# A change to a kernel

A Trainium2 kernel in raw Bass. Each change is traced through the code before it is run; then its result is given, and at the end why.

## The inputs

The reference program's inputs, by name, type and shape:

~~~text
x: float32 [32, 56, 128]
ctx_768: float32 [32, 1500, 96]
g_xattn: float32 [4]
g_ffn: float32 [4]
L0_xattn_Wq: float32 [128, 128]
L0_xattn_bq: float32 [128]
L0_xattn_Wk: float32 [96, 128]
L0_xattn_bk: float32 [128]
L0_xattn_Wv: float32 [96, 128]
L0_xattn_bv: float32 [128]
L0_xattn_Wo: float32 [128, 128]
L0_xattn_bo: float32 [128]
L0_xattn_ln_gamma: float32 [128]
L0_xattn_ln_beta: float32 [128]
L0_ffn_gate_w: float32 [128, 64]
L0_ffn_gate_b: float32 [64]
L0_ffn_w1: float32 [64, 128, 512]
L0_ffn_b1: float32 [64, 512]
L0_ffn_w2: float32 [64, 512, 128]
L0_ffn_b2: float32 [64, 128]
L1_xattn_Wq: float32 [128, 1024]
L1_xattn_Wk: float32 [96, 1024]
L1_xattn_Wv: float32 [96, 1024]
L1_xattn_Wo: float32 [1024, 128]
L1_xattn_bo: float32 [128]
L1_ffn_router_w: float32 [128, 16]
L1_ffn_wg_r: float32 [16, 128, 32]
L1_ffn_wu_r: float32 [16, 128, 32]
L1_ffn_wd_r: float32 [16, 32, 128]
L1_ffn_wg_s: float32 [2, 128, 64]
L1_ffn_wu_s: float32 [2, 128, 64]
L1_ffn_wd_s: float32 [2, 64, 128]
L2_xattn_W_d2v: float32 [128, 96]
L2_xattn_b_d2v: float32 [128]
L2_xattn_W_img: float32 [128, 128]
L2_xattn_b_img: float32 [128]
L2_xattn_W_txt: float32 [128, 128]
L2_xattn_b_txt: float32 [128]
L2_xattn_W_att0: float32 [64, 128]
L2_xattn_b_att0: float32 [64]
L2_xattn_W_att1: float32 [64, 128]
L2_xattn_b_att1: float32 [64]
L2_xattn_W_f1: float32 [512, 256]
L2_xattn_b_f1: float32 [512]
L2_xattn_W_f2: float32 [128, 512]
L2_xattn_b_f2: float32 [128]
L2_ffn_gate_w: float32 [128, 8]
L2_ffn_sw_gate: float32 [128, 128]
L2_ffn_sw_up: float32 [128, 128]
L2_ffn_sw_down: float32 [128, 128]
L2_ffn_ew_gate: float32 [8, 128, 128]
L2_ffn_ew_up: float32 [8, 128, 128]
L2_ffn_ew_down: float32 [8, 128, 128]
L3_xattn_Wq: float32 [128, 128]
L3_xattn_bq: float32 [128]
L3_xattn_Wk: float32 [96, 128]
L3_xattn_bk: float32 [128]
L3_xattn_Wv: float32 [96, 128]
L3_xattn_bv: float32 [128]
L3_xattn_Wo: float32 [128, 128]
L3_xattn_bo: float32 [128]
L3_ffn_w1: float32 [512, 128]
L3_ffn_b1: float32 [512]
L3_ffn_w2: float32 [128, 512]
L3_ffn_b2: float32 [128]
~~~

## The kernel

This version passes the check below. Parts that the changes do not touch are left out, as marked.

~~~python
from contextlib import ExitStack
import numpy as np
import concourse.bass as bass
from concourse import mybir
F32 = mybir.dt.float32
F32R = mybir.dt.float32r
BF16 = mybir.dt.bfloat16
I16 = mybir.dt.int16
I32 = mybir.dt.int32
U32 = mybir.dt.uint32
ALU = mybir.AluOpType
ACT = mybir.ActivationFunctionType
AX = mybir.AxisListType
B, NQ, D = 32, 56, 128
NK, DC = 1500, 96
T = B * NQ
CH = 448
NCH = T // CH
TT = 112
NT = T // TT
H = 16
HQ = H * NQ
# ... lines 23 to 25 left out
KT, KP = 12, 125
KA = DC + 1
# ... lines 28 to 31 left out
class Signal:
    def __init__(self, nc, name):
        self.sem = nc.alloc_semaphore(name)
        self.base = 0
    def at(self, n):
        return self.base + n
class Core:
    def __init__(self, nc, ctx, d, out):
        self.nc, self.ctx, self.d, self.out = nc, ctx, d, out
        self.ps = ctx.enter_context(nc.psum_tensor("ps", [128, 8, 512], F32))
# ... lines 42 to 55 left out
    def sig(self, name):
        s = Signal(self.nc, f"{name}_{self.part}")
        self.signals.append(s)
        return s
    def new_signals(self, later=False):
        nc, old = self.nc, self.signals
        if later:
            self.done += old
        elif old:
            with nc.Block() as block:
                @block.gpsimd
                def _(pool):
                    nc.clear_and_free_semaphores([s.sem for s in old])
# ... lines 69 to 76 stand in the diff
        self.squared = self.sig("squared")
        self.var_ready = self.sig("var_ready")
        self.std_ready = self.sig("std_ready")
        self.inverse_ready = self.sig("inverse_ready")
        self.inverse_spread = self.sig("inverse_spread")
    def linker(self, eng, which):
        s = self.step[which]
        def link(ins):
            ins.then_inc(s.sem, 1)
            s.base += 1
            eng.wait_ge(s.sem, s.base)
# ... lines 88 to 92 left out
def v(core, name, p=128):
    n = VECS.index(name)
    return core.vec[0:p, n:n + 1]
def start_up(core):
    nc, d = core.nc, core.d
    loaded, g_in = core.sig("loaded"), core.sb("g_in", [128, 8])
    consts, zeroed = core.sig("consts"), core.sig("zeroed")
    with nc.Block() as block:
# ... lines 101 to 116 left out
        def _(pool):
            nc.gpsimd.memset(core.ident[:, :], 0.0).then_inc(zeroed.sem, 1)
            pool.wait_ge(zeroed.sem, 1)
            nc.gpsimd.affine_select(out=core.ident[:, :], in_=core.ident[:, :], compare_op=ALU.not_equal,
                                    fill=1.0, base=0, pattern=[[-1, 128]],
# ... lines 122 to 124 left out
            for j in range(2):
                nc.gpsimd.affine_select(out=core.sum_row[:, j, :].rearrange("p (g c) -> p g c", c=32),
                                        in_=core.sum_row[:, j, :].rearrange("p (g c) -> p g c", c=32),
                                        compare_op=ALU.not_equal, fill=1.0, base=-((DH + 1) * j + DH),
                                        pattern=[[-32, 4], [0, 32]],
                                        channel_multiplier=1).then_inc(consts.sem, 1)
def layer_norm(core, src, dst, tag, finish=None, loads=None, gated=None, aside=None, fills=None, room=None):
    nc, ps = core.nc, core.ps
# ... lines 133 to 136 left out
    done, core.done = core.done, []
    with ExitStack() as ctx:
# ... lines 139 to 144 left out
        with nc.Block() as block:
            if loads:
                @block.sync
                def _(sp):
                    loads(sp)
# ... lines 150 to 157 left out
            def _(pe):
                for c in range(NCH):
                    if gated:
                        pe.wait_ge(added.sem, added.at(c + 1))
                    nc.tensor.matmul(ps[:, c, 0:CH], core.J[:, :], src[:, columns(c)],
                                     start=True, stop=True).then_inc(mean.sem, 1)
                for c in range(NCH):
# ... lines 165 to 170 left out
                for c in range(NCH):
# ... lines 172 to 179 left out
            def _(act):
# ... lines 181 to 183 left out
                for c in range(NCH):
# ... lines 185 to 187 left out
                nc.scalar.activation(sd[:, :], ps[0:TT, 4, 0:NT], ACT.Sqrt, bias=core.eps[0:TT, :]).then_inc(std.sem, 1)
            @block.vector
            def _(dve):
# ... lines 191 to 198 left out
                for c in range(NCH):
# ... lines 200 to 206 left out
                dve.wait_ge(cen.sem, cen.at(NCH))
# ... lines 208 to 219 left out
def context_statistics(core, rk, amax, csum):
    nc, d = core.nc, core.d
    with ExitStack() as ctx:
# ... lines 223 to 225 left out
        half = core.sb("cs_half", [KP, 2, KT, D // 2], F32, ctx)
# ... lines 227 to 233 left out
        with nc.Block() as block:
# ... lines 235 to 245 left out
            def _(pool):
                nc.gpsimd.memset(ct[DC:KA, :, :], 1.0).then_inc(ones_row.sem, 1)
                pool.sem_inc(halved.sem, 2)
# ... lines 249 to 255 left out
            def _(pe):
                pe.sem_inc(projected.sem, CS)
# ... lines 258 to 269 left out
            def _(act):
                act.sem_inc(squared.sem, 2)
                act.sem_inc(summed.sem, CS)
                act.wait_ge(ones_row.sem, 1)
                with act.Fori(0, B // CS) as i:
                    for s in range(CS):
                        act.wait_ge(ct_in[s].sem, 16 * i + 16)
                        act.wait_ge(summed.sem, CS * i + s + CS)
                        nc.scalar.activation(junk[:, :], ct[:, s, :], ACT.Copy,
                                             accum_out=csum[:, bass.ds(CS * i + s, 1)]).then_inc(summed.sem, 1)
# ... lines 280 to 287 left out
            def _(dve):
                link = core.linker(dve, "dve")
                dve.sem_inc(reduced.sem, 2)
                dve.sem_inc(maxed.sem, CS)
# ... lines 292 to 305 left out
def l2_norm_queries(core, qp, qn):
    nc, d = core.nc, core.d
    w_in = core.sig("l2q_w_in")
    mm1, qpd, sqd, mm2, nrm, inverted, spread = (core.sig(f"l2q_{n}") for n in (
        "mm", "qp", "sq", "sum", "norm", "inverted", "spread"))
    with ExitStack() as ctx:
# ... lines 312 to 316 left out
        with nc.Block() as block:
# ... lines 318 to 321 left out
            def _(pe):
                pe.wait_ge(w_in.sem, 16)
                for c in range(NCH):
                    nc.tensor.matmul(core.ps[:, c, 0:CH], wq[:, :], core.xn[:, c * CH:(c + 1) * CH],
                                     start=True, stop=True).then_inc(mm1.sem, 1)
                for c in range(NCH):
# ... lines 328 to 333 left out
                for c in range(NCH):
# ... lines 335 to 340 left out
            def _(act):
                for c in range(NCH):
                    s = slice(c * CH, (c + 1) * CH)
                    act.wait_ge(qpd.sem, c + 1)
                    nc.scalar.activation(x2[:, s], qp[:, s], ACT.Square).then_inc(sqd.sem, 1)
# ... lines 346 to 348 left out
            def _(dve):
                link = core.linker(dve, "dve")
                for c in range(NCH):
                    dve.wait_ge(mm1.sem, c + 1)
                    nc.vector.tensor_scalar(qp[:, c * CH:(c + 1) * CH], core.ps[:, c, 0:CH],
                                            v(core, "L0_bq"), None, ALU.add).then_inc(qpd.sem, 1)
                dve.wait_ge(qpd.sem, NCH)
# ... lines 356 to 358 left out
                for c in range(NCH):
                    s = slice(c * CH, (c + 1) * CH)
                    dve.wait_ge(spread.sem, c + 1)
                    link(nc.vector.tensor_tensor(qn[:, s], qp[:, s], core.ps[:, c, 0:CH], ALU.mult))
HB = B // 2
NP = HB // 2
QV = H // 4 * NQ
def fold_weights(core, L, M, N, cq, scale, keep_max, dh, values, norm=None):
    nc, d, ps = core.nc, core.d, core.ps
    with ExitStack() as c2:
        w_in, m_mm, m_sb = (core.sig(f"{L}_{n}") for n in ("w_in", "fold_mm", "fold_sb"))
        loads = []
        if N is not None:
            wva = core.sb(f"{L}_wva", [dh, H, KA], F32, c2)
            wo = core.sb(f"{L}_wo", [dh, H, D], F32, c2)
            loads += [(wva[:, :, :], "WvA"), (wo[:, :, :], "Wo")]
        if keep_max:
            wqt = core.sb(f"{L}_wqt", [dh, H, D], F32, c2)
            wka = core.sb(f"{L}_wka", [dh, H, KA], F32, c2)
            bqh = core.sb(f"{L}_bqh", [dh, H], F32, c2)
            loads += [(wqt[:, :, :], "WqT"), (wka[:, :, :], "WkAT"), (bqh[:, :], "bqh")]
        else:
            loads += [(M[:, :, :], "WkBD")]
        if values:
            loads += [(values[0][:, :], "WvE"), (values[1][:, :, :], "WoE")]
        nw = 16 * len(loads)
        def load(sp):
            for dst, name in loads:
# ... lines 387 to 390 left out
        with nc.Block() as block:
            if not norm:
                block.sync(load)
            if N is None and not keep_max:
                return
            @block.tensor
            def _(pe):
                pe.wait_ge(w_in.sem, nw)
                for h in range(H):
                    g, k = h // 4, h % 4
                    mm = nc.tensor.matmul(ps[0:KA, 4 + g, k * D:(k + 1) * D], wva[:, h, :], wo[:, h, :],
                                          start=True, stop=True)
                    if keep_max:
                        mm = nc.tensor.matmul(ps[:, g, k * KA:(k + 1) * KA], wqt[:, h, :], wka[:, h, :],
                                              start=True, stop=True)
                mm.then_inc(m_mm.sem, 1)
                if keep_max:
                    pe.wait_ge(m_sb.sem, 4)
                    for h in range(H):
                        mm = nc.tensor.matmul(ps[0:KA, 0, h:h + 1], wka[:, h, :], bqh[:, h:h + 1],
# ... lines 411 to 413 left out
            def _(dve):
                dve.wait_ge(m_mm.sem, 1)
                if keep_max:
                    for g in range(4):
                        nc.vector.tensor_copy(M[:, 4 * g:4 * g + 4, :].rearrange("p h n -> p (h n)"),
                                              ps[:, g, 0:4 * KA]).then_inc(m_sb.sem, 1)
                for g in range(4):
                    nc.vector.tensor_copy(N[:, 4 * g:4 * g + 4, :].rearrange("p h n -> p (h n)"),
                                          ps[0:KA, 4 + g, :]).then_inc(m_sb.sem, 1)
                if keep_max:
# ... lines 424 to 476 stand in the diff
PAIRS = H // 2
def in_parts(link, nc, parts, rest, src):
    for n, part in enumerate(parts):
        link(nc.vector.tensor_copy(part, src))
        if n < 2:
            link(nc.vector.tensor_tensor(rest, src, part, ALU.subtract))
            src = rest
# ... lines 484 to 489 left out
def attention_normed(core, L, qn, bo, rk, bit, image):
    nc, d, ps = core.nc, core.d, core.ps
    S = {n: core.sig(f"{L}_{n}").sem for n in NORMED_SIGNALS}
    KEYS_AT, VALUES_AT, IMAGE_AT_ = (0, 2, 6), (1, 3, 5, 7), (4, 8, 10)
    PICK_AT, SPREAD_AT, PROJECT_AT = 9, 9, 11
    with ExitStack() as ctx:
# ... lines 496 to 503 left out
        CT = [sb(f"ct{s}", [KA, NK]) for s in range(3)]
        turn, WK, WVE, WOE = sb("turn", [D, D]), sb("wk", [KA, D]), sb("wve", [KA, D]), sb("woe", [128, 4, D])
# ... lines 506 to 521 left out
        def queries(b):
            return QS[b.r % 6][:, 0:HQ].rearrange("p (m j q) -> p m j q", j=2, q=NQ)
# ... lines 524 to 535 left out
        with nc.Block() as block:
            @block.sync
            def _(sp):
                def place_keys(b, part):
                    made = (S["keys_first"], S["keys_second"], S["keys_third"])[part]
                    sp.wait_ge(made, b.lin(3, 3))
# ... lines 542 to 545 left out
                def store_image(b, c):
                    sp.wait_ge(S["img_seen"], b.lin(3, c + 1))
                    sp.dma_start(image.first[b.r:b.r + 1, :, columns(c)]
# ... lines 549 to 580 left out
            def _(pool):
                for t in CT:
                    nc.gpsimd.memset(t[DC:KA, :], 1.0).then_inc(S["ones_row"], 1)
# ... lines 584 to 592 left out
                def place_queries(b):
                    if b.r >= 6:
                        pool.wait_ge(S["scored"], b.lin(12, -60))
                    for u, (_, part) in enumerate(PRODUCTS):
                        for j in range(2):
                            r0 = u + NPROD * DH * j
                            pool.dma_start(queries(b)[r0:r0 + NPROD * DH:NPROD, :, j, :],
# ... lines 600 to 754 left out
            def _(act):
# ... lines 756 to 765 left out
                def copy_sums(b):
# ... lines 767 to 769 left out
                    nc.scalar.activation(UE[:, b.r % 4, :], ps[:, 4, 0:QV], ACT.Copy).then_inc(S["u_copied"], 1)
                def widen(b):
# ... lines 772 to 774 left out
                    for n in range(2):
                        nc.scalar.activation(wide[:, n, :].rearrange("p (c g d) -> p c g d", c=2, g=4),
                                             RC[:, 2 * n:2 * n + 2, :].unsqueeze(3).to_broadcast([2 * NQ, 2, 4, 32]),
                                             ACT.Copy).then_inc(S["sums_widened"], 1)
# ... lines 779 to 805 left out
            def _(dve):
# ... lines 807 to 812 left out
                def copy_values(b, g):
# ... lines 814 to 816 left out
                    nc.vector.tensor_copy(by_head(VS[b.r % 2])[:, 3 * H * g:3 * H * (g + 1), 0:DH],
# ... lines 818 to 831 left out
                def see_image(b, c):
# ... lines 833 to 837 left out
                    nc.vector.tensor_reduce(image.most[:, g:g + 1], image_bank(c), AX.X, ALU.max)
                    nc.vector.tensor_reduce(image.least[:, g:g + 1], image_bank(c), AX.X, ALU.min
# ... lines 840 to 853 left out
                def add_out(b):
                    dve.wait_ge(S["projected"], pair(b) + 1)
                    o = core.OT[:, b.lin(NQ, 0):b.lin(NQ, 2 * NQ)]
                    nc.vector.scalar_tensor_tensor(out=o, in0=ps[:, 5, 0:2 * NQ], scalar=bo, in1=o,
# ... lines 858 to 898 left out
                def chunks(t):
                    return t.rearrange("p (c n) -> p c n", c=NCH)
                in_parts(link, nc, [chunks(t[:, :]) for t in qparts],
                         chunks(P[:, :, :].rearrange("p s n -> p (s n)")), ps[:, 0:NCH, 0:CH])
                dve.wait_ge(S["q_zeroed"], 6)
                dve.sem_inc(S["q_split"], 1)
# ... lines 905 to 918 left out
QT = HQ // 128
CG = (3 * QT + 1) // 2
WIDE = {"raw_in0": 16 * NP, "raw_in1": 16 * NP, "hi_in0": 16 * NP, "hi_in1": 16 * NP,
        "keys_split0": 3 * NP, "keys_split1": 3 * NP, "rows_in0": 16 * NP, "rows_in1": 16 * NP,
        "qb_ready0": NP, "qb_ready1": NP, "ctr_in0": 16 * NP, "ctr_in1": 16 * NP,
        "chunk_scored": 2 * CG * NP, "chunk_maxed": 2 * CG * NP, "max_ready": 2 * NP,
        "max_negated": 2 * NP, "max_in0": 16 * NP, "max_in1": 16 * NP,
        "scored": 24 * NP, "exped": 24 * NP + 2, "weighed": 24 * NP + 2, "u_copied": 2 * NP + 1,
# ... lines 927 to 934 stand in the diff
    M = core.sb(f"{L}_M", [D, H, KA], F32, outer)
    cq = core.sb(f"{L}_cq", [KA, H], F32, outer)
    S = {n: core.sig(f"{L}_{n}") for n in [*WIDE, "ones_set"]}
    with outer:
        fold_weights(core, L, M, N, cq, scale, True, 64, None, norm)
# ... lines 940 to 953 stand in the diff
    CR = [sb(f"cr{s}", [DC, NK], F32R) for s in range(2)]
    QH = [sb(f"qh{s}", [KA, HQ], F32R) for s in range(2)]
    QL = [sb(f"ql{s}", [DC, HQ], F32R) for s in range(2)]
    CH = [sb(f"ch{s}", [KA, NK], F32R) for s in range(2)]
    CL = [sb(f"cl{s}", [DC, NK], F32R) for s in range(2)]
    CN = [sb(f"cn{s}", [KP, KT, KA]) for s in range(2)]
    P = sb("p", [KP, 2, HQ])
    RAW = [sb(f"raw{s}", [DC, NK]) for s in range(2)]
    UE = sb("ue", [KA, HQ])
    UN = sb("un", [DC, H, 2, NQ])
    mp = sb("mp", [128, 3 * QT])
    mu = sb("mu", [128, QT])
    mc = sb("mc", [128, HB, QT])
    dn, dr = (qp[DC:DC + 8, n, 0:TT] for n in range(2))
# ... lines 968 to 974 left out
    U = ps[0:KA, 4:6, 0:HALF]
# ... lines 976 to 981 left out
    def batch(ap, i, s):
        return ap[bass.ds(2 * i + s + b0, 1), :, :].rearrange("o p n -> (o p) n")
    def negated(i, s):
        return mc[:, bass.ds(2 * i + s, 1), :].rearrange("p o n -> p (o n)")
    def folded(i, s):
        return qp[0:DC, bass.ds(2 * i + s, 1), :].rearrange("p o n -> p (o n)")
    def image_part(t, i, c):
        return t[bass.ds(2 * i + (c // 3 + b0), 1), :, c % 3 * 500:(c % 3 + 1) * 500].rearrange("o p n -> (o p) n")
    def image_column(t, i, c):
        return t[:, bass.ds(6 * i + (c + 3 * b0), 1)]
    def groups_by(k):
        return k // KT * CG + min(k % KT + 1, CG)
    def pairs(eng, body, last=1):
        body(0, False, True, True)
        with eng.Fori(1, NP - last) as i:
# ... lines 997 to 1011 left out
    def loads(sp):
        for s in range(2):
            raw_keys(sp, 0, s)
            rows(sp, 0, s)
    def rounded_loads(pool):
        for s in range(2):
            first_pass_keys(pool, 0, s)
        for s in range(2):
# ... lines 1020 to 1029 stand in the diff
                sp.wait_ge(*at("den_inverted", 2 * i + s + 1))
                sp.dma_start(den.rearrange("o (t n) -> (o t) n", t=8), dr).then_inc(S["den_stored"].sem, 16)
                sp.wait_ge(*at("den_stored", 32 * i + 16 * s + 16))
                sp.dma_start(RB[:, :], den.to_broadcast([DC, HQ])).then_inc(S["den_in"].sem, 16)
            def body(i, prev, nxt, after):
                if prev:
                    invert(i - 1, 1)
# ... lines 1037 to 1047 left out
        def _(pool):
# ... lines 1049 to 1065 left out
            def max_row(i, s):
                pool.wait_ge(*at("max_negated", 2 * i + s + 1))
                pool.dma_start(QH[s][DC:KA, :], negated(i, s)).then_inc(S[f"max_in{s}"].sem, 16)
            def norm(i, s):
                pool.wait_ge(*at("den_in", 32 * i + 16 * s + 16))
                nc.gpsimd.tensor_tensor(UN[:, :, s, :], heads(UE[0:DC, :]), heads(RB[:, :]), ALU.mult
                                        ).then_inc(S["u_normed"].sem, 1)
            for s in range(2):
                first_pass_inputs(0, s, False)
            for s in range(2):
# ... lines 1076 to 1083 stand in the diff
                    if s == 0 and prev:
                        norm(i - 1, 1)
                    if s == 1:
                        norm(i, 0)
                    if nxt:
                        pool.wait_ge(*at("scored", 24 * i + 12 * s + 12))
                        split_keys(i + 1, s)
                    if after:
                        pool.wait_ge(*at("chunk_scored", 2 * CG * i + 3 * CG + CG * s))
# ... lines 1093 to 1098 left out
        def _(pe):
            def chunks(i, s, k, ahead=False):
# ... lines 1101 to 1103 left out
                if not ahead:
                    pe.wait_ge(*at("chunk_maxed", 2 * CG * i + CG * s + k))
                elif CG * s + k >= 2:
                    pe.wait_ge(*at("chunk_maxed", CG * s + k - 1))
                bank = 0 if ahead and (CG * s + k) % 2 == 1 else 6
                for a in range(2 if k < CG - 1 else 1):
                    t, c = (2 * k + a) // 3, (2 * k + a) % 3
                    mm = nc.tensor.matmul(ps[:, bank + a, 0:500], QB[s][:, t * 128:(t + 1) * 128],
                                          CR[s][:, c * 500:(c + 1) * 500], start=True, stop=True)
                mm.then_inc(S["chunk_scored"].sem, 1)
            def project(i):
                pe.wait_ge(*at("u_normed", 2 * i + 3))
                for h in range(H):
                    mm = nc.tensor.matmul(ps[:, 6, 0:2 * NQ], N[0:DC, h, :],
                                          UN[:, h, :, :].rearrange("p s q -> p (s q)"),
                                          start=(h == 0), stop=(h == H - 1))
# ... lines 1120 to 1144 left out
            def make_image(i, k, nxt):
# ... lines 1146 to 1149 left out
                if nxt:
                    pe.wait_ge(*at("chunk_maxed", 2 * CG * i + 2 * CG + groups_by(k)))
                else:
                    pe.wait_ge(*at("chunk_maxed", 2 * CG * i + 2 * CG))
# ... lines 1154 to 1156 left out
            def aside(i, k, prev, nxt):
                if k == 10 and prev:
                    if nxt:
                        pe.wait_ge(*at("chunk_maxed", 2 * CG * i + 2 * CG + groups_by(k)))
                    project(i - 1)
            def body(i, prev, nxt, after):
                for k in range(24):
                    if nxt:
# ... lines 1165 to 1168 left out
                        if k % KT < CG:
                            chunks(i + 1, k // KT, k % KT)
                    if k % KT:
                        weigh(i, k)
                        aside(i, k, prev, nxt)
                        make_image(i, k, nxt)
                    if k + 2 < 24:
                        score(i, k + 2)
                    elif nxt:
                        score(i + 1, k - 22)
# ... lines 1179 to 1190 stand in the diff
            project(NP - 1)
        @block.scalar
        def _(act):
            act.sem_inc(S["exped"].sem, 2)
            act.sem_inc(S["u_copied"].sem, 1)
            def out(i):
                act.wait_ge(*at("projected", i + 1))
                nc.scalar.activation(core.OT[:, bass.ds((2 * i + b0) * NQ, 2 * NQ)], ps[:, 6, 0:2 * NQ],
                                     ACT.Identity, bias=bo).then_inc(S["out_copied"].sem, 1)
            def copy_sums(i, s):
                act.wait_ge(*at("weighed", 24 * i + 12 * s + 14))
                act.wait_ge(*at("u_normed", 2 * i + s + 1))
                nc.scalar.activation(two(UE[:, :]), U, ACT.Copy).then_inc(S["u_copied"].sem, 1)
            def load_image(i, c):
                act.dma_start(IX[:, :], image_part(image.first, i, c)).then_inc(S["img_in"].sem, 16)
            def value(i, c, again=True):
# ... lines 1207 to 1209 left out
                nc.scalar.activation(IY[:, :], IX[:, :], ACT.Identity, scale=bit.out[:, jin:jin + 1],
                                     bias=v(core, "d2v")).then_inc(S["img_valued"].sem, 1)
            def keep_image(i, c, again):
# ... lines 1213 to 1216 left out
                nc.scalar.activation(IO[c % 2][:, :], ps[:, 7, 0:500], ACT.Copy,
                                     accum_out=image_column(image.sums, i, c)).then_inc(S["img_kept"].sem, 1)
            def store_image(i, c):
                act.wait_ge(*at("img_kept", 6 * i + c + 1))
                act.dma_start(image_part(image.second, i, c), IO[c % 2][:, :]
                              ).then_inc(S[f"img_out{c % 2}"].sem, 16)
            def image_step(i, n, prev, nxt):
                for c, k in enumerate(IMAGE_AT):
                    if n == k + 2:
                        keep_image(i, c, prev or c >= 2)
                    if n == k + 3:
                        store_image(i, c)
                        if c < 5 or nxt:
                            value(i, c + 1) if c < 5 else value(i + 1, 0)
                    if n == k + 4 and (c < 4 or nxt):
# ... lines 1232 to 1241 stand in the diff
                    if n == 12 and prev:
                        out(i - 1)
                    if n == 1 and prev:
                        copy_sums(i - 1, 1)
                    if n == 13:
                        copy_sums(i, 0)
                    act.wait_ge(*at("scored", 24 * i + n + 1))
# ... lines 1249 to 1257 left out
        def _(dve):
            dve.sem_inc(S["weighed"].sem, 2)
            dve.sem_inc(S["u_normed"].sem, 1)
            def chunk_max(i, s, k, ahead=False):
                bank = 0 if ahead and (CG * s + k) % 2 == 1 else 6
                n = 2 if k < CG - 1 else 1
                dve.wait_ge(*at("chunk_scored", 2 * CG * i + CG * s + k + 1))
                nc.vector.tensor_reduce(mp[:, 2 * k:2 * k + n], ps[:, bank:bank + n, 0:500],
                                        AX.X, ALU.max).then_inc(S["chunk_maxed"].sem, 1)
                if k < CG - 1:
                    return
                dve.wait_ge(*at("chunk_maxed", 2 * CG * i + CG * s + CG))
# ... lines 1270 to 1286 left out
            def see_image(i, c):
                dve.wait_ge(*at("img_kept", 6 * i + c + 1))
                nc.vector.tensor_reduce(image_column(image.most, i, c), IO[c % 2][:, :], AX.X, ALU.max)
                nc.vector.tensor_reduce(image_column(image.least, i, c), IO[c % 2][:, :], AX.X, ALU.min
                                        ).then_inc(S["img_seen"].sem, 1)
            def body(i, prev, nxt, after):
                for k in range(24):
                    if nxt and k % KT < CG:
# ... lines 1295 to 1306 left out
            for s in range(2):
                for k in range(CG):
# ... lines 1309 to 1312 left out
    for name, n in WIDE.items():
        S[name].base += n
def by_head(values):
    return values[:, :, :, :].rearrange("p t m (j e) -> p (t m j) e", j=2)
class Batch:
# ... lines 1318 to 1324 left out
    def there(self):
        return self.turn is not None or 0 <= self.r < B
    def lin(self, a, c):
        if self.turn is None:
# ... lines 1329 to 1341 left out
def attention_clipped(core, L, src, bo, scale, clip, csum, norm):
    nc, d, ps = core.nc, core.d, core.ps
    S = {n: core.sig(f"{L}_{n}").sem for n in CLIP_SIGNALS}
    with ExitStack() as ctx:
        clipped_pass(core, L, S, src, bo, scale, clip, csum, ctx, norm)
def clipped_pass(core, L, S, src, bo, scale, clip, csum, ctx, norm):
    nc, d, ps = core.nc, core.d, core.ps
# ... lines 1349 to 1354 left out
    WQ, WK, WVE, WOE = sb("wq", [D, D]), sb("wk", [KA, D]), sb("wve", [KA, D]), sb("woe", [128, 4, D])
    CK, CV = sb("ck", [KA, NK]), sb("cv", [KA, NK])
# ... lines 1357 to 1366 left out
    b0, b1 = sb("b0", [TT, 8], BF16), sb("b1", [TT, 8], BF16)
# ... lines 1368 to 1375 left out
    def queries(b):
        return QS[b.r % 4][:, 0:HQ].rearrange("p (m j q) -> p m j q", j=2, q=NQ)
# ... lines 1378 to 1445 left out
    def loads(sp):
        for dst, name in ((WQ[:, :], "WqP"), (WK[:, :], "WkP"), (WVE[:, :], "WvE"), (WOE[:, :, :], "WoE"),
                          (WO[:, :], "WoN")):
            sp.dma_start(dst, d[f"{L}_{name}"]).then_inc(S["w_in"], 16)
        load_keys(sp, first)
        load_values(sp, first)
        sp.wait_ge(S["w_in"], 80)
        sp.wait_ge(S["ck_in"], 16)
        sp.wait_ge(S["cv_in"], 16)
    def fills(pool):
        for t in (CK, CV):
            nc.gpsimd.memset(t[DC:KA, :], 1.0).then_inc(S["ones_row"], 1)
# ... lines 1458 to 1471 left out
    with nc.Block() as block:
# ... lines 1473 to 1594 left out
        def _(pe):
# ... lines 1596 to 1708 left out
            def make_queries(c):
                nc.tensor.matmul(ps[:, c, 0:CH], WQ[:, :], src[:, c * CH:(c + 1) * CH], start=True, stop=True
                                 ).then_inc(S["q_made"], 1)
# ... lines 1712 to 1759 left out
        def _(act):
            def copy_values(b, g):
                act.wait_ge(S["values_made"], b.lin(4, g + 1))
                nc.scalar.activation(by_head(VS[b.r % 2])[:, 3 * H * g:3 * H * (g + 1), 0:DH],
                                     ps[0:KP, 5, 0:3 * D].rearrange("p (h c) -> p h c", c=DH),
                                     ACT.Copy).then_inc(S["values_copied"], 1)
            def copy_keys(b, c):
# ... lines 1767 to 1773 left out
                nc.scalar.activation(Kf[:, columns(c)], key_bank(b, c), ACT.Copy).then_inc(S["keys_copied"], 1)
# ... lines 1775 to 1784 left out
            def copy_turned(b):
                act.wait_ge(S["turned"], b.lin(1, 1))
                nc.scalar.activation(LBT[:, :], ps[0:8, 5, 128:128 + TT], ACT.Copy)
                nc.scalar.activation(MT[:, :], ps[0:24, 5, 0:TT], ACT.Copy).then_inc(S["turn_copied"], 1)
            def copy_sums(b):
# ... lines 1790 to 1792 left out
                nc.scalar.activation(UE[:, b.r % 2, :], ps[:, 4, 0:QV], ACT.Copy).then_inc(S["u_copied"], 1)
            def widen(b):
# ... lines 1795 to 1798 left out
                for n in range(2):
                    nc.scalar.activation(wide(n).rearrange("p (c g d) -> p c g d", c=2, g=4),
                                         RC[:, 2 * n:2 * n + 2, :].unsqueeze(3).to_broadcast([2 * NQ, 2, 4, 32]),
                                         ACT.Copy).then_inc(S["sums_widened"], 1)
# ... lines 1803 to 1808 left out
            def out(b):
                act.wait_ge(S["projected"], half_of(b, 1))
                nc.scalar.activation(core.OT[:, bass.ds(b.lin(NQ, 0), 2 * NQ)], ps[:, 5, 0:2 * NQ],
                                     ACT.Identity, bias=bo).then_inc(S["out_copied"], 1)
# ... lines 1813 to 1864 left out
        def _(dve):
# ... lines 1866 to 1871 left out
            def split_queries(c):
# ... lines 1873 to 1875 left out
                dve.sem_inc(S["q_split"], 1)
# ... lines 1877 to 1978 left out
def experts0(core, gate):
    nc, d, ps = core.nc, core.d, core.ps
    R = E0 * CAP
    TT, NT, HT = 128, T // 128, T // 256
# ... lines 1983 to 1985 left out
    with ExitStack() as ctx:
# ... lines 1987 to 1996 left out
        def load_weights(eng, e2, s):
            for src, dst in ((d["L0_w1"], w1), (d["L0_w2"], w2)):
                eng.dma_start(dst[:, s, :, :], src[e2, :, :, :]).then_inc(wt_in[s].sem, 16)
            eng.dma_start(b2[:, s, :], d["L0_b2"][e2, :, :]).then_inc(wt_in[s].sem, 16)
        with ExitStack() as c1:
# ... lines 2002 to 2006 left out
            at = sb("at", [TT, NT, 8], U32, c=c1)
# ... lines 2008 to 2015 left out
            S = {n: core.sig(f"moe_{n}").sem for n in names}
# ... lines 2017 to 2021 left out
            with nc.Block() as block:
# ... lines 2023 to 2054 left out
                def _(act):
                    act.wait_ge(S["turned"], NT)
                    nc.scalar.activation(xnn[:, :, :].rearrange("p t n -> p (t n)"),
                                         ps[0:TT, 2:6, :].rearrange("p b n -> p (b n)")[:, 0:T],
                                         ACT.Copy).then_inc(S["rows_copied"], 1)
# ... lines 2060 to 2063 left out
                def _(pool):
# ... lines 2065 to 2069 left out
                    nc.gpsimd.affine_select(out=tri[:, :], in_=tri[:, :], compare_op=ALU.is_gt, fill=0.0,
                                            base=0, pattern=[[1, TT]],
# ... lines 2072 to 2083 left out
                def _(dve):
# ... lines 2085 to 2088 left out
                    for b in range(2):
# ... lines 2090 to 2094 left out
                        for t in range(HT * b, HT * b + HT):
                            ins = nc.vector.max(top[:, t, :], V[:, t, :])
                        link(ins)
                        for t in range(HT * b, HT * b + HT):
                            ins = nc.vector.max_index(at[:, t, :], top[:, t, :], V[:, t, :])
                        link(ins)
                    link(nc.vector.tensor_copy(idx[:, :, :], at[:, :, :]))
                    for k in range(TOPK0):
                        ins = nc.vector.tensor_tensor(hot[k][:, :, :], im[:, :].unsqueeze(1).to_broadcast([TT, NT, E0]),
# ... lines 2104 to 2133 left out
        with ExitStack() as c2:
# ... lines 2135 to 2142 left out
            S = {n: core.sig(f"moe_{n}").sem for n in names}
# ... lines 2144 to 2273 left out
        with ExitStack() as c3:
# ... lines 2275 to 2277 left out
            S = {n: core.sig(f"moe_{n}").sem for n in [f"gathered{g}" for g in range(len(groups))]
                 + ["gates_act", "gates_dve", "mix_turned"]}
            with nc.Block() as block:
# ... lines 2281 to 2290 left out
                def _(act):
                    for t in range(NT):
                        nc.scalar.activation(by_gate[0][:, t, :], core.ident[:, :], ACT.Copy,
                                             scale=gat[0][:, t:t + 1]).then_inc(S["gates_act"], 1)
# ... lines 2295 to 2317 left out
def gated_experts(core, L, tag, n_exp, n_chunk, eps, gate, gated):
    nc, d, ps = core.nc, core.d, core.ps
    EA = n_exp + 1
    E3 = 3 * EA
    with ExitStack() as ctx:
# ... lines 2323 to 2337 left out
        S = {n: core.sig(f"{L}f_{n}").sem for n in names}
# ... lines 2339 to 2341 left out
        def loads(sp):
            sp.dma_start(wr[:, :], d[f"{L}_wr"]).then_inc(S["wr_in"], 16)
            sp.dma_start(ex32[:, :, :], d[f"{L}_ex"]).then_inc(S["ex_in"], 16)
            sp.dma_start(wg[:, :, :], d[f"{L}_wg"]).then_inc(S["wg_in"], 16)
            sp.dma_start(wu[:, :, :], d[f"{L}_wu"]).then_inc(S["wu_in"], 16)
            sp.dma_start(wd[:, :, :], d[f"{L}_wd"]).then_inc(S["wd_in"], 16)
        layer_norm(core, core.xT, core.xn, tag, loads=loads, gated=gated)
# ... lines 2349 to 2407 left out
        feed_forward(core, S, n_chunk, (wg, wu, wd), (sg, t1, hh), gate, ex=ex, combT=combT)
def feed_forward(core, S, n_chunk, weights, bufs, gate, ex=None, combT=None, b1=None, b2=None):
    nc, ps = core.nc, core.ps
    wg, wu, wd = weights
    sg, t1, hh = bufs
    with nc.Block() as block:
# ... lines 2414 to 2445 left out
        def _(act):
            if wu is None:
                act.sem_inc(S["hidden"], 2)
            with act.Fori(0, NCH) as i:
                for c in range(n_chunk):
                    s = c % 2
                    act.wait_ge(S["lifted"], n_of(i, c) + 1)
                    if wu is None:
                        act.wait_ge(S["lowered"], free(i, c))
                        nc.scalar.activation(hh[:, s, :], ps[:, 3 * s, 0:CH], ACT.Gelu,
                                             bias=b1[c]).then_inc(S["hidden"], 1)
# ... lines 2457 to 2460 left out
        def _(dve):
            dve.sem_inc(S["lowered"], 2)
            dve.sem_inc(S["added"], 1)
            if wu is not None:
                dve.sem_inc(S["hidden"], 2)
# ... lines 2466 to 2486 left out
def binarized_mlp(core, gate, gated):
    nc, d, ps = core.nc, core.d, core.ps
    with ExitStack() as ctx:
# ... lines 2490 to 2496 left out
        S = {n: core.sig(f"bin_{n}").sem for n in ("w_in", "signed", "binarized", "turned", "lifted",
# ... lines 2498 to 2548 left out
        self.core, self.q = core, {}
# ... lines 2550 to 2563 left out
def quantize_weights(core, bit, names, norm=None):
    nc, d, ps = core.nc, core.d, core.ps
# ... lines 2566 to 2613 left out
    nc, ps = core.nc, core.ps
# ... lines 2615 to 2661 left out
def bit_attend(core, bit, VI, FU, image):
    nc, d, ps = core.nc, core.d, core.ps
    order = attend_order()
    NJ, place = len(order), {t: j for j, t in enumerate(order)}
    AHEAD = 4
    with ExitStack() as ctx:
        V = VI[:, :].bitcast(BF16)
# ... lines 2669 to 2682 left out
        add = core.sb("bat_add", [D, 2 * NQ], F32, ctx)
        sm = core.sb("bat_sm", [128, 2, 4], F32, ctx)
        S = {n: core.sig(f"bat_{n}").sem for n in
# ... lines 2686 to 2692 left out
        with nc.Block() as block:
# ... lines 2694 to 2701 left out
            def _(pe):
                def query(j):
# ... lines 2704 to 2708 left out
                    if a == 1:
                        pe.wait_ge(S["fused"], place[0, i] + 1)
# ... lines 2711 to 2817 left out
            def _(act):
                def copy_query(j):
# ... lines 2820 to 2822 left out
                    nc.scalar.activation(QW[:, :, :].rearrange("p s q -> p (s q)"), ps[:, 7, 0:2 * NQ],
                                         ACT.Copy).then_inc(S["q_copied"], 1)
                def copy_values(b, lo, hi, bank):
                    k = b // 2
                    act.wait_ge(S["v_turned"], 2 * b + (1 if lo == 0 else 2))
                    if k >= 4:
                        act.wait_ge(S["weighed"], place[1, k - 4] + 1)
                    nc.scalar.activation(VT[k % 4][:, b % 2, lo:hi, :].rearrange("p t n -> p (t n)"),
                                         ps[0:KP, bank, :].bitcast(BF16)[:, 0:(hi - lo) * 128],
                                         ACT.Copy).then_inc(S["vt_copied"], 1)
# ... lines 2833 to 2840 left out
                def copy_out(j):
                    act.wait_ge(S["o_turned"], j + 1)
                    nc.scalar.activation(OT[:, :, :].rearrange("p s q -> p (s q)"), ps[:, 7, 0:128],
                                         ACT.Copy).then_inc(S["ot_copied"], 1)
                def make_add(j):
# ... lines 2846 to 2849 left out
                    nc.scalar.activation(add[:, :], ps[:, 7, 0:2 * NQ], ACT.Identity, scale=cs[:, a, 2:3],
                                         bias=cs[:, a, 3:4]).then_inc(S["add_made"], 1)
                def value(b):
# ... lines 2853 to 2855 left out
                    nc.scalar.activation(Y[:, :], VI[:, b * NK:(b + 1) * NK], ACT.Identity,
                                         scale=bit.out[:, jimg:jimg + 1], bias=v(core, "img")
# ... lines 2858 to 2982 left out
def quantized(core, bit, link, dst, src, k, tmp, p=128):
# ... lines 2984 to 2986 left out
def bit_linear(core, bit, name, q, dst, relu, tag):
    nc, ps = core.nc, core.ps
    p, kt, outs = BITS[name]
    j = bit.weight(name)
    S = {n: core.sig(f"{tag}_{n}").sem for n in ("made", "copied")}
    no = outs // 128
    with nc.Block() as block:
        @block.tensor
        def _(pe):
            for o in range(no):
                for c in range(NCH):
# ... lines 2998 to 3003 left out
                    mm.then_inc(S["made"], 1)
        @block.scalar
        def _(act):
            for o in range(no):
                bias = v(core, name if no == 1 else f"{name}_{o}")
                for c in range(NCH):
                    n = o * NCH + c
                    act.wait_ge(S["made"], n + 1)
                    nc.scalar.activation(dst[:, o, c * CH:(c + 1) * CH], ps[:, n % 8, 0:CH],
                                         ACT.Relu if relu else ACT.Identity, scale=bit.out[:, j:j + 1],
                                         bias=bias).then_inc(S["copied"], 1)
def bit_attention(core, bit, image, norm):
    nc, ps = core.nc, core.ps
    with ExitStack() as ctx:
# ... lines 3018 to 3023 left out
        with ExitStack() as c1:
            V = core.sb("bit_V", [128, B * NK], I16, c1)
# ... lines 3026 to 3071 left out
def build(nc, d, out):
    with ExitStack() as ctx:
        core = Core(nc, ctx, d, out)
# ... lines 3075 to 3080 left out
        bit, image = Bit(core, ctx), Image(core)
# ... lines 3082 to 3129 left out
    ctx = f["ctx_768"]
# ... lines 3131 to 3147 left out
    for L, dh in (("L0", 8), ("L1", 64), ("L3", 8)):
# ... lines 3149 to 3227 left out
~~~

## The check

Each version is built for the chip and then run in the instruction-level simulator with its race detector on. The run must end, and the outputs must be finite and agree with the reference within bounds. A version can fail by a data race, a semaphore race, a deadlock, NaN or inf, wrong values, a read of memory that it has not written, or a refusal by the build. The simulator fills memory that was never written with NaN and refuses most reads of bytes that still belong to an earlier tile.

## Change 1, to the kernel above

~~~diff
--- before.py
+++ after.py
@@ -69,8 +69,6 @@
         self.signals = []
         self.part += 1
         self.step = {e: self.sig(f"{e}_step") for e in ("dve", "act", "pe", "pool")}
-        self.queries_made, self.queries_act, self.queries_dve = (
-            self.sig(f"queries_{n}") for n in ("made", "act", "dve"))
         self.gate_added = self.sig("gate_added")
         self.mean_ready = self.sig("mean_ready")
         self.centred = self.sig("centred")
@@ -424,53 +422,33 @@
                     dve.wait_ge(m_mm.sem, 2)
                     nc.vector.tensor_scalar(cq[:, :], ps[0:KA, 0, 0:H], scale, None,
                                             ALU.mult).then_inc(m_sb.sem, 1)
-def make_queries(core, qp, M, cq, src, scale, half, loads, rounded_loads):
+def first_queries(core, S, qp, M, cq, src, scale, half, rounded_loads):
     nc, ps = core.nc, core.ps
-    qmm, qa, qd_ = core.queries_made, core.queries_act, core.queries_dve
-    nch = NCH // 2
+    b0 = half * HB
+    def at(name, n):
+        return S[name].sem, S[name].at(n)
+    def bank(h):
+        return ps[0:DC, h // 4, h % 4 * 2 * NQ:(h % 4 + 1) * 2 * NQ].rearrange("p (b q) -> p b q", q=NQ)
+    def place(h):
+        return qp[0:DC, 0:2, h * NQ:(h + 1) * NQ]
     with nc.Block() as block:
-        block.sync(loads)
         block.gpsimd(rounded_loads)
         @block.tensor
         def _(pe):
-            with pe.Fori(0, nch) as c:
-                for h in range(H):
-                    w = qa if h % 2 == 0 else qd_
-                    pe.wait_ge(w.sem, w.at(8 * c + h // 2 + 1))
-                    nc.tensor.matmul(ps[0:KA, h % 8, 0:CH], M[:, h, :],
-                                     src[:, bass.ds(c * CH + half * nch * CH, CH)],
-                                     start=True, stop=True).then_inc(qmm.sem, 1)
-        def bank(h):
-            return ps[0:KA, h % 8, 0:CH].rearrange("p (b q) -> p b q", q=NQ)
-        def place(h, c):
-            return qp[0:KA, bass.ds(c * 8, 8), h * NQ:(h + 1) * NQ]
+            for h in range(H):
+                nc.tensor.matmul(ps[0:DC, h // 4, h % 4 * 2 * NQ:(h % 4 + 1) * 2 * NQ], M[:, h, 0:DC],
+                                 src[:, b0 * NQ:(b0 + 2) * NQ], start=True, stop=True
+                                 ).then_inc(S["early_made"].sem, 1)
         @block.scalar
         def _(act):
-            act.sem_inc(qa.sem, 4)
-            with act.Fori(0, nch) as c:
-                for h in range(0, H, 2):
-                    act.wait_ge(qmm.sem, qmm.at(H * c + h + 1))
-                    if cq is not None:
-                        ins = nc.scalar.activation(place(h, c), bank(h), ACT.Identity,
-                                                   bias=cq[:, h:h + 1], scale=scale)
-                    else:
-                        ins = nc.scalar.activation(place(h, c), bank(h), ACT.Copy)
-                    ins.then_inc(qa.sem, 1)
+            for h in (h for h in range(H) if h // 4 % 2 == 0):
+                act.wait_ge(*at("early_made", h // 4 * 4 + 4))
+                nc.scalar.activation(place(h), bank(h), ACT.Identity, bias=cq[0:DC, h:h + 1], scale=scale)
         @block.vector
         def _(dve):
-            dve.sem_inc(qd_.sem, 4)
-            with dve.Fori(0, nch) as c:
-                for h in range(1, H, 2):
-                    dve.wait_ge(qmm.sem, qmm.at(H * c + h + 1))
-                    if cq is not None:
-                        ins = nc.vector.tensor_scalar(place(h, c), bank(h), scale, cq[:, h:h + 1],
-                                                      ALU.mult, ALU.add)
-                    else:
-                        ins = nc.vector.tensor_copy(place(h, c), bank(h))
-                    ins.then_inc(qd_.sem, 1)
-    qmm.base += H * nch
-    qa.base += H * nch // 2 + 4
-    qd_.base += H * nch // 2 + 4
+            for h in (h for h in range(H) if h // 4 % 2 == 1):
+                dve.wait_ge(*at("early_made", h // 4 * 4 + 4))
+                nc.vector.tensor_scalar(place(h), bank(h), scale, cq[0:DC, h:h + 1], ALU.mult, ALU.add)
 PRODUCTS = [(0, 0), (0, 1), (1, 0), (1, 1), (0, 2), (2, 0)]
 NPROD = len(PRODUCTS)
 PF = 2 * DH
@@ -927,8 +905,10 @@
         "den_out": 32 * NP, "den_stored": 32 * NP, "den_in": 32 * NP, "den_inverted": 2 * NP,
         "u_normed": 2 * NP + 1, "projected": NP, "out_copied": NP,
         "img_in": 96 * NP, "img_valued": 6 * NP, "img_scaled": 6 * NP, "img_rounded": 6 * NP,
+        "early_made": H, "late_made": 2 * H, "late_copied": 2 * H,
         "img_made": 6 * NP, "img_kept": 6 * NP, "img_seen": 6 * NP, "img_out0": 48 * NP, "img_out1": 48 * NP}
 IMAGE_AT = (1, 4, 7, 13, 16, 19)
+LATE_BATCHES = (HB - 2) // 2
 def attention_wide(core, L, src, bo, scale, bit, image, norm):
     outer = ExitStack()
     N = core.sb(f"{L}_N", [KA, H, D], F32, outer)
@@ -940,14 +920,15 @@
         for half in range(2):
             with ExitStack() as ctx:
                 qp = core.sb(f"{L}_qp{half}", [DC + 8, HB, HQ], F32, ctx)
-                def queries(loads, rounded_loads):
-                    make_queries(core, qp, M, cq, src, scale, half, loads, rounded_loads)
-                attend_wide(core, f"{L}{half}", S, qp, N, bo, half, ctx, bit, image, queries)
-def attend_wide(core, tag, S, qp, N, bo, half, ctx, bit, image, queries):
+                attend_wide(core, f"{L}{half}", S, qp, (M, cq, src, scale), N, bo, half, ctx, bit, image)
+def attend_wide(core, tag, S, qp, query, N, bo, half, ctx, bit, image):
     nc, d, ps = core.nc, core.d, core.ps
     b0 = half * HB
+    M, cq, src, scale = query
     def at(name, n):
         return S[name].sem, S[name].at(n)
+    def late_batches(e):
+        return 2 + LATE_BATCHES * (e // H)
     def sb(name, shape, dt=F32):
         return core.sb(f"{tag}_{name}", shape, dt, ctx)
     QB = [sb(f"qb{s}", [DC, HQ], F32R) for s in range(2)]
@@ -1020,10 +1001,12 @@
             high_keys(pool, 0, s)
         for s in range(2):
             nc.gpsimd.tensor_copy(CH[s][DC:KA, :], core.ones[DC:KA, 0:1].to_broadcast([1, NK])).then_inc(S["ones_set"].sem, 1)
-    queries(loads, rounded_loads)
+    first_queries(core, S, qp, M, cq, src, scale, half, rounded_loads)
     with nc.Block() as block:
         @block.sync
         def _(sp):
+            sp.wait_ge(*at("ctr_in1", 16))
+            loads(sp)
             def invert(i, s):
                 sp.wait_ge(*at("u_copied", 2 * i + s + 2))
                 sp.dma_start(dn, UE[DC:KA, :]).then_inc(S["den_out"].sem, 16)
@@ -1076,8 +1059,10 @@
                 split_keys(0, s, False)
             for s in range(2):
                 pool.wait_ge(*at("chunk_scored", CG * s + CG))
+                pool.wait_ge(*at("late_copied", H))
                 first_pass_inputs(1, s)
             max_row(0, 0)
+            pool.wait_ge(*at("late_copied", 2 * H))
             def body(i, prev, nxt, after):
                 max_row(i, 1)
                 for s in range(2):
@@ -1179,12 +1164,22 @@
                     if k % KT == 0:
                         aside(i, k, prev, nxt)
                         weigh(i, k)
+            def late_query(e):
+                if e >= 4:
+                    pe.wait_ge(*at("late_copied", e - 3))
+                c = (b0 + late_batches(e)) * NQ
+                nc.tensor.matmul(ps[0:DC, 2 + e % 4, 0:LATE_BATCHES * NQ], M[:, e % H, 0:DC], src[:, c:c + LATE_BATCHES * NQ],
+                                 start=True, stop=True).then_inc(S["late_made"].sem, 1)
             pe.wait_ge(S["ones_set"].sem, 2 * half + 2)
             for s in range(2):
                 for k in range(CG):
                     chunks(0, s, k, True)
+                    late_query(CG * s + k)
+            for e in range(2 * CG, 2 * H):
+                late_query(e)
             pe.wait_ge(*at("chunk_maxed", 2 * CG))
             score(0, 0)
+            pe.wait_ge(*at("late_copied", 2 * H))
             score(0, 1)
             pairs(pe, body)
             pe.wait_ge(*at("u_normed", 2 * NP))
@@ -1232,10 +1227,19 @@
                         j = (i, c + 2) if c < 4 else (i + 1, c - 4)
                         act.wait_ge(*at("img_valued", 6 * i + c + 2))
                         load_image(*j)
+            def copy_late_query(e):
+                act.wait_ge(*at("late_made", e + 1))
+                n, h = late_batches(e), e % H
+                nc.scalar.activation(qp[0:DC, n:n + LATE_BATCHES, h * NQ:(h + 1) * NQ],
+                                     ps[0:DC, 2 + e % 4, 0:LATE_BATCHES * NQ].rearrange("p (b q) -> p b q", q=NQ),
+                                     ACT.Identity, bias=cq[0:DC, h:h + 1], scale=scale
+                                     ).then_inc(S["late_copied"].sem, 1)
             load_image(0, 0)
             value(0, 0, False)
             act.wait_ge(*at("img_valued", 1))
             load_image(0, 1)
+            for e in range(2 * H):
+                copy_late_query(e)
             def body(i, prev, nxt, after):
                 for n in range(24):
                     image_step(i, n, prev, nxt)
~~~

### Trace

1. Hunks in order.
 - `new_signals`: the three `queries_*` signals go.
 - `make_queries` becomes `first_queries`: 16 matmuls into PSUM banks 0 to 3, with copies into `qp[0:DC, 0:2, ...]` and signal `early_made`. No `block.sync(loads)`.
 - `WIDE`: `early_made` H, `late_made` and `late_copied` 2H. `LATE_BATCHES` is (16-2)//2 = 7.
 - `attend_wide` receives `(M, cq, src, scale)` and defines `late_batches`.
 - SP: waits `ctr_in1` 16, then runs `loads(sp)` in the main block.
 - Pool: waits `late_copied` H before `first_pass_inputs(1, s)`, and 2H before the body.
 - PE: `late_query(e)`, banks 2 to 5, 22 calls among the first chunks and 10 after; waits 2H before `score(0, 1)`.
 - ACT: 32 `copy_late_query` calls before the body.

2. Is every query element of `qp` written? The early part covers batches 0 and 1 for all 16 heads. For e = 0..15, `late_batches` gives 2, so batches 2..8; for e = 16..31 it gives 9, so batches 9..15. HB is 16, so the cover is exact. Source columns are `(b0 + n) * NQ` for 7*56 = 392 columns; in half 1 the last start is (16+9)*56 = 1400, ending at 1792 = T. The early source is b0*56 over 112 columns. All are in bounds.

3. Row DC of `qp` used to receive a product through `qp[0:KA]` and no longer does. Does a reader need it? `folded` reads `qp[0:DC, ...]`, `QB` and `QL` have DC partitions, and `QH[s][DC:KA, :]` is filled from `negated` by `max_row`. The other use of partitions 96 to 103 is `dn`, written by the DMA from `UE[DC:KA, :]`, and `dr`. No printed reader needs the old row.

4. Early products. The output `ps[0:DC, h // 4, h % 4 * 112 : ...]` ends at 448 of 512, inside one bank. Four `start=True` matmuls share a bank at disjoint columns. The Trainium skill's PSUM page says `first_mm` clears bits, not data, and none of these accumulates, so earlier columns keep their values. For h = 0..3 ACT waits `early_made` 4, which counts the whole of bank 0; for h = 4..7 DVE waits 8. By the last group, h = 12..15, DVE waits 16. PE finishes a bank before a reader starts, and ACT has banks 0 and 2 while DVE has 1 and 3. There is no collision.

5. The early copies carry no increment; who orders them before Pool's `first_pass_inputs(0, s, False)`? They stand in a `with nc.Block()` that ends before the main block opens. In the removed version nothing printed waited for the last `qa` and `qd_` increments after that block either, so its end was the ordering; but that is inherited use rather than a rule printed here. `fold_weights` separates its last `cq` write from later users the same way: the write increments `m_sb`, whose final value no printed line awaits. The block end is a join of engines by the code's construction; the residual doubt is small.

6. SP loads. RAW and rows now arrive only in the main block. Could `rounded_loads` in the earlier block need them? It runs `first_pass_keys`, `high_keys` and the ones copies. The bodies are left out, so whether `high_keys` waits for `raw_in` cannot be read; the signal `hi_in` counts 16 per trip, so it is a DMA of its own. The new SP wait, `ctr_in1` 16, is met by key loads of the first pass in a block already issued. Base plus 16 is the first DMA's full count, the only count that means all data landed. A second DMA on `ctr_in1` belongs to `first_pass_inputs(1, 1)`, after `chunk_scored` 22, whose matmuls read the first data, so it cannot complete the first count. Then `split_keys(0, s, False)` gets its inputs without Pool having to release SP.

7. Late loop by hand. e = 0..3 fill banks 2, 3, 4, 5 with no wait. e = 4 waits `late_copied` 1, which is the copy of e = 0 out of bank 2. e = 21 waits 18, the copy of e = 17 in bank 3, and 21 % 4 + 2 = 3. e = 31 waits 28, the copy of e = 27 in bank 5. ACT waits `late_made` e + 1 each time. Reuse of each bank is closed by `pe.wait_ge(*at("late_copied", e - 3))`.

8. Bank neighbours. `chunks(..., True)` uses banks 0,1 for odd counts and 6,7 for even, and DVE reduces those same banks; late banks 2 to 5 are disjoint. Does `score(0, 0)` touch 2 or 3 before the 2H wait? `score` is left out; two alternating score buffers with `exped` primed by 2, `U` in banks 4:6 and chunks in 6,7 fit banks 0:2 for k = 0 and 2:4 for k = 1. `chunk_maxed` 2*CG frees bank 0 for the former, `late_copied` 2H frees 2 to 5 for the latter and for `weigh`.

9. Deadlock question. Pool at s = 0 waits `chunk_scored` 11 and then `late_copied` 16, which needs PE to pass e = 15, that is s = 1, k = 4. Those chunks need `QB[1]` and `CR[1]`, prepared by Pool's `first_pass_inputs(0, 1, False)` and `first_pass_keys` before. ACT reaches its copies after `value(0, 0, False)` and image loads, whose printed waits are on its own `img_in` and `img_valued`. `score(0, 0)` may need `max_row`, but all 32 late products precede it. No cycle appears.

10. Premature reads of `qp`. `first_pass_inputs(1, s)` takes batches 2 and 3, all in e = 0..15, closed by `late_copied` H. Later batches are taken in the body, after 2H. The DMA into `dn` touches partitions 96 up, apart from ACT's rows 0 to 95. Lines 1270 to 1286 of DVE are left out.

11. Operands. The late matmul is [128,96] by [128,392], at most one bank, with F32 tiles. ACT reads `[96,7,56]` from PSUM and writes the same shape, with bias `cq[0:DC, h:h+1]`; the early DVE form has scalars `scale` and a [96,1] pointer. `M` and `cq` live in `outer`, written by `fold_weights` earlier and still allocated in the main block. The copies give scale*product + cq on both engines, as before.

12. Semaphore totals per half: early 16, late_made 32, late_copied 32, matching `WIDE`, whose bases advance after each half; half 1 waits start above them. Three signals leave and three come. The removed `make_queries` had its caller in the replaced closure; no other printed caller remains, since the clipped pass has its own local one.

13. Forecast: a pass. The riskiest new access is the late product's overwrite of PSUM banks 2 to 5 beside ACT's reads, closed by `late_copied` e - 3 and the 2H wait before `score(0, 1)`. What remains uncertain is the left-out `score` and `high_keys`; a PSUM race through `score(0, 0)` would come first among faults, then a deadlock through a raw-key wait.

Verdict before the run: it passes the check (chance of passing: 82 in 100).

### Result

The version passed the check. It also gave the right result on a Trainium2 chip.

## Why change 1 passed

A near version failed with a data race:

~~~text
PsumBankConflict: PSUM bank conflict (core 0): Activation READ(ps) and the earlier PE WRITE(ps) both use PSUM bank 0, partitions 0-31, and nothing orders them: the earlier instruction is PE instruction #8091 and engine Activation is only synchronized with PE instructions through #8088.
Prior Instruction I-16405 :  PE Matmult out=[dt.float32@ps_set+336:[[4096, 96], [1, 112]]] in=[dt.float32@xn_set:[[1792, 128], [1, 112]], dt.float32@L1_M_set+291:[[1552, 128], [1, 96]]] start_tensor_calc=True stop_tensor_calc=True tile_size=(128, 128) tile_position=(0, 0)  update:S[L1_early_made_5]++1
[cut]
~~~

From that version to this one:

~~~diff
--- before.py
+++ after.py
@@ -442,11 +442,11 @@
         @block.scalar
         def _(act):
-            for h in range(0, H, 2):
-                act.wait_ge(*at("early_made", h + 1))
+            for h in (h for h in range(H) if h // 4 % 2 == 0):
+                act.wait_ge(*at("early_made", h // 4 * 4 + 4))
                 nc.scalar.activation(place(h), bank(h), ACT.Identity, bias=cq[0:DC, h:h + 1], scale=scale)
         @block.vector
         def _(dve):
-            for h in range(1, H, 2):
-                dve.wait_ge(*at("early_made", h + 1))
+            for h in (h for h in range(H) if h // 4 % 2 == 1):
+                dve.wait_ge(*at("early_made", h // 4 * 4 + 4))
                 nc.vector.tensor_scalar(place(h), bank(h), scale, cq[0:DC, h:h + 1], ALU.mult, ALU.add)
 PRODUCTS = [(0, 0), (0, 1), (1, 0), (1, 1), (0, 2), (2, 0)]
~~~

The weak place is `first_queries`: four heads share a PSUM bank, since `bank(h)` takes `ps[0:DC, h // 4, ...]` at columns `h % 4 * 2 * NQ`, 112 apart. PE fills a bank with four matmuls, so a reader must wait for all four. The line `act.wait_ge(*at("early_made", h // 4 * 4 + 4))`, and the same on DVE, does that: 4 for bank 0, 8, 12 and 16 for the rest. The filter `h // 4 % 2` gives ACT banks 0 and 2 and DVE banks 1 and 3, so those two never share a bank here.

The near version waited `early_made` h + 1 and split heads by parity. Its message shows this: the write at `ps_set+336` is 3 * 112, head 3 in bank 0 (`L1_M_set+291` is 3 * 97), PE #8091. Activation was synchronized only through #8088, three instructions back, so likely its read is that of head 0. The columns are disjoint, yet the bank is shared.

The rule is in the message and on the Trainium skill's PSUM page: two engines may not access one bank and quadrant at once, whatever the columns. By the code, parity would also have put ACT and DVE in one bank; the message does not report that pair. The late products use banks 2 to 5, and `late_copied` e - 3 orders each reuse.

The trace in hindsight. The forecast was right. Step 4 decided it: it counted the whole bank for each wait and gave ACT and DVE separate banks. Step 9 is false in one place. "whose printed waits are on its own `img_in` and `img_valued`": the only wait printed there is on `img_valued` 1; `img_in` appears only as an increment, and the inside of `value` is partly left out. "PE's other wait is on DVE's `chunk_maxed`": PE also waits `ones_set` 2 * half + 2, raised by Pool. Steps 6 and 8 rested on left-out bodies, the first-pass loads and `score`, and step 5 on what a block's end orders. The run shows no race, deadlock or bad value from these doubts.

To carry over. When several matmul outputs are packed into one PSUM bank and quadrant, check that each reader waits for the last write there that nothing orders after the read, and that two reading engines are not given the same bank and quadrant with nothing to order them, even at disjoint columns.
